# A change to a kernel

A Trainium2 kernel in Tile. Each change is traced through the code before it is run; then its result is given, and at the end why.

## The inputs

From the reference program:

~~~python
kernel_name = 'mk_xattn_seq_d4_seqx_r8_bc9e06'
~~~

The reference program's inputs, by name, type and shape:

~~~text
x: float32 [32, 64, 256]
ctx_2048: float32 [32, 64, 256]
mask_1x1xSxS2_fc1: float32 [1, 1, 64, 64]
mask_Bx1xSxS2_ff1: float32 [32, 1, 64, 64]
L0_xattn_w_qk: float32 [64, 64]
L0_xattn_w_v: float32 [64, 64]
L0_xattn_b_v: float32 [64]
L0_xattn_w_t: float32 [64, 64]
L0_xattn_b_t: float32 [64]
L1_xattn_ln1_s: float32 [256]
L1_xattn_ln1_b: float32 [256]
L1_xattn_w_qkv: float32 [256, 768]
L1_xattn_b_qkv: float32 [768]
L1_xattn_w_ao: float32 [256, 256]
L1_xattn_b_ao: float32 [256]
L1_xattn_ln2_s: float32 [256]
L1_xattn_ln2_b: float32 [256]
L1_xattn_w_q: float32 [256, 256]
L1_xattn_b_q: float32 [256]
L1_xattn_w_kv: float32 [256, 512]
L1_xattn_b_kv: float32 [512]
L1_xattn_w_co: float32 [256, 256]
L1_xattn_b_co: float32 [256]
L1_xattn_ln3_s: float32 [256]
L1_xattn_ln3_b: float32 [256]
L1_xattn_w1: float32 [256, 1024]
L1_xattn_b1: float32 [1024]
L1_xattn_w2: float32 [1024, 256]
L1_xattn_b2: float32 [256]
L2_xattn_ln1_s: float32 [256]
L2_xattn_ln1_b: float32 [256]
L2_xattn_w_qkv: float32 [256, 768]
L2_xattn_b_qkv: float32 [768]
L2_xattn_w_ao: float32 [256, 256]
L2_xattn_b_ao: float32 [256]
L2_xattn_ln2_s: float32 [256]
L2_xattn_ln2_b: float32 [256]
L2_xattn_w_q: float32 [256, 256]
L2_xattn_b_q: float32 [256]
L2_xattn_w_kv: float32 [256, 512]
L2_xattn_b_kv: float32 [512]
L2_xattn_w_co: float32 [256, 256]
L2_xattn_b_co: float32 [256]
L2_xattn_ln3_s: float32 [256]
L2_xattn_ln3_b: float32 [256]
L2_xattn_w1: float32 [256, 1024]
L2_xattn_b1: float32 [1024]
L2_xattn_w2: float32 [1024, 256]
L2_xattn_b2: float32 [256]
L3_xattn_ln1_w: float32 [256]
L3_xattn_ln1_b: float32 [256]
L3_xattn_ln2_w: float32 [256]
L3_xattn_ln2_b: float32 [256]
L3_xattn_maa_x: float32 [256]
L3_xattn_maa_w1: float32 [256, 160]
L3_xattn_maa_w2: float32 [5, 32, 256]
L3_xattn_maa_stack: float32 [5, 256]
L3_xattn_time_decay: float32 [256]
L3_xattn_decay_w1: float32 [256, 64]
L3_xattn_decay_w2: float32 [64, 256]
L3_xattn_faaaa: float32 [32, 8]
L3_xattn_Wr: float32 [256, 256]
L3_xattn_Wk: float32 [256, 256]
L3_xattn_Wv: float32 [256, 256]
L3_xattn_Wg: float32 [256, 256]
L3_xattn_Wo: float32 [256, 256]
L3_xattn_gn_w: float32 [256]
L3_xattn_gn_b: float32 [256]
L3_xattn_ffn_maa_k: float32 [256]
L3_xattn_ffn_maa_r: float32 [256]
L3_xattn_ffn_Wk: float32 [256, 256]
L3_xattn_ffn_Wr: float32 [256, 256]
L3_xattn_ffn_Wv: float32 [256, 256]
~~~

## The kernel

This version passes the check below. Parts that the changes do not touch are left out, as marked.

~~~python
from contextlib import ExitStack
import concourse.bass as bass
import concourse.tile as tile
from concourse import mybir
from concourse.masks import make_identity
from concourse._compat import with_exitstack
PARAMS = (-7.0,-0.2,-4.0,-0.9,0.0,1.0,1.3,6.8,0.4,0.5,1.5,0.8,0.6,1.0,0.4,1.5,1.4,1.1,0.5,0.7,0.7)
(
    L0_AT0, L0_AT1, L0_LOAD, PROJ, CPROJ, PROJ_D, CORE_D, MLP, MLP_S, MLP_D, GAP, MLP_LOAD,
    LEAD, SLOT, START, R1_D, R2, R2_D, F0, F1, F1_D,
) = PARAMS
L0_AT = (L0_AT0, L0_AT1)
FP = mybir.dt.float32
FPR = mybir.dt.float32r
AF = mybir.ActivationFunctionType
ALU = mybir.AluOpType
AX = mybir.AxisListType
B, S, E = 32, 64, 256
T = B * S
P = 128
NG = 4
NT = T // P // NG
GB = B // NG
GR = T // NG
NH, HD = 16, 16
FF = 4 * E
RH, RS = 32, 8
XM = 32
LN_EPS = 1e-5
_VEC_SIZES = [("L0_b_t", 1)]
for _l in ("L1", "L2"):
    _VEC_SIZES += [
        (f"{_l}_{n}", c)
        for n, c in [
            ("ln1_s", 2), ("ln1_b", 2), ("ln2_s", 2), ("ln2_b", 2), ("ln3_s", 2), ("ln3_b", 2),
            ("b_q1", 2), ("b_k1", 2), ("b_v1", 2), ("b_q2", 2), ("b_k2", 2), ("b_v2", 2), ("b1", 8),
        ]
    ]
_VEC_SIZES += [
    (f"L3_{n}", 2)
    for n in (
        "ln1_w", "ln1_b", "ln2_w", "ln2_b", "maa_x", "gn_w", "gn_b", "ffn_maa_k", "ffn_maa_r",
        "time_decay", "faaaa",
    )
] + [("L3_maa_stack", 10)]
VEC = {}
_at = 0
for _n, _c in _VEC_SIZES:
    VEC[_n] = _at
    _at += _c
NVEC = _at
ROWS = ["L1_b_ao", "L1_b_co", "L1_b2", "L2_b_ao", "L2_b_co", "L2_b2", "L0_b_v"]
ROW = {n: i for i, n in enumerate(ROWS)}
W3 = {n: i for i, n in enumerate(["Wk", "Wv", "Wr", "Wg", "Wo", "ffn_Wk", "ffn_Wr", "ffn_Wv"])}
def timed(pieces, t0, t1):
    total, at, out = sum(c for c, _ in pieces) or 1.0, 0.0, []
    for c, piece in pieces:
        out.append((t0 + (t1 - t0) * (at + c / 2) / total, piece))
        at += c
    return out
def emit(*timed_lists):
    for _, piece in sorted((p for ps in timed_lists for p in ps), key=lambda p: p[0]):
        piece()
@with_exitstack
def tile_xattn_stack(ctx: ExitStack, tc: tile.TileContext, a: dict, out: bass.AP):
    nc = tc.nc
    PSUM = bass.MemoryType.PSUM
    const = ctx.enter_context(tc.tile_pool(name="const", bufs=1))
    small = ctx.enter_context(tc.tile_pool(name="small", bufs=4))
    psum = ctx.enter_context(tc.tile_pool(name="psum", bufs=2, space=PSUM))
    dram = ctx.enter_context(tc.tile_pool(name="dram", bufs=2, space=bass.MemoryType.DRAM))
    work = ctx.enter_context(tc.tile_pool(name="work", bufs=2))
    XN, LNT = 2, 4
    BUFS = {"mm": 2, "sc": 2, "tp": 2, "pc": 1, "pd": 1}
    def bank(name, tag="mm"):
        return psum.tile([P, 512], FP, tag=tag, name=name, bufs=BUFS[tag])
# ... lines 77 to 79 left out
    xg = [const.tile([P, NT, E], FP, name=f"x{g}") for g in range(NG)]
    vecs = const.tile([P, NVEC], FP, name="vecs")
    nc.scalar.dma_start(vecs, a["vecs"])
    ident = const.tile([P, P], FP, name="ident")
    make_identity(nc, ident)
    half = const.tile([P, 8], FP, name="half")
    nc.vector.memset(half, -0.5)
    tiny = const.tile([P, 3], FP, name="tiny")
    nc.vector.memset(tiny[:, 0:1], 1e-7)
    nc.vector.memset(tiny[:, 1:2], LN_EPS)
    nc.vector.memset(tiny[:, 2:3], 0.0)
    def vec(name, i=0):
        c = VEC[name] + i
        return vecs[:, c : c + 1]
    def row(name):
        r = const.tile([P, E], FP, tag="row", name=name, bufs=3)
        nc.scalar.dma_start(r, a["rows"][ROW[name]].partition_broadcast(P))
        return r
    def by_batch(ap):
        return ap.rearrange("p (b t) -> p b t", b=GB)
    def layernorm_T(stage, g, u, tag, evac, then=None, btag="mm", xtag="xn", pool=work, bufs=None, step=None):
        assert at_stage[g, u] == stage
        js = range(2 * u, 2 * u + 2)
        stats = small.tile([P, 2, 6], FP, tag="stats", name=f"stats_{tag}_{u}")
        mv = small.tile([P, 2, 2], FP, tag="mv", name=f"mv_{tag}_{u}")
        for i, j in enumerate(js):
            nc.vector.bn_stats(stats[:, i, :], xg[g][:, j, :])
            nc.vector.bn_aggr(mv[:, i, :], stats[:, i, :])
        rstd = small.tile([P, 2], FP, tag="rstd", name=f"rstd_{tag}_{u}")
        nc.gpsimd.tensor_scalar(rstd, mv[:, :, 1], 1.0, LN_EPS, ALU.mult, ALU.add)
        nc.gpsimd.tensor_tensor(rstd, rstd, half[:, :2], ALU.pow)
        nmr = small.tile([P, 2], FP, tag="nmr", name=f"nmr_{tag}_{u}")
        nc.vector.scalar_tensor_tensor(nmr, mv[:, :, 0], -1.0, rstd, ALU.mult, ALU.mult)
        xn = pool.tile([P, 2, E], FP, tag=xtag, name=f"xn_{tag}_{u}", bufs=bufs or XN)
        for i, j in enumerate(js):
            nc.scalar.activation(
                xn[:, i, :], xg[g][:, j, :], AF.Identity, bias=nmr[:, i : i + 1], scale=rstd[:, i : i + 1]
            )
        if then:
            then()
        ps = bank(f"pln_{tag}_{u}", btag).rearrange("p (c t) -> p c t", c=2)
        for c in range(2):
            for i in range(2):
                nc.tensor.transpose(ps[:, c, i * P : (i + 1) * P], xn[:, i, c * P : (c + 1) * P], ident)
        evac(ps)
        if step:
            matrix, evac_step = step
            ps = bank(f"pst_{tag}_{u}", btag).rearrange("p (c t) -> p c t", c=2)
            for c in range(2):
                for i in range(2):
                    nc.tensor.matmul(
                        ps[:, c, i * P : (i + 1) * P], xn[:, i, c * P : (c + 1) * P], matrix,
                        start=True, stop=True,
                    )
            evac_step(ps)
    def split(hi, lo, src):
        nc.scalar.copy(hi, src)
        nc.vector.tensor_tensor(lo, src, hi, ALU.subtract)
    def product(ps, terms):
        n = 3 * len(terms)
        for i, (sta, mov) in enumerate(terms):
            for k, (x, y) in enumerate(((0, 0), (0, 1), (1, 0))):
                at = 3 * i + k
                nc.tensor.matmul(ps, sta[x], mov[y], start=(at == 0), stop=(at == n - 1))
    def project_T(ps, w, cols, src):
        for c in range(2):
            nc.tensor.matmul(ps, w[:, c, cols], src[:, c, :], start=(c == 0), stop=(c == 1))
    at_stage = {}
    def add_to_x(g, u, ps):
        xs = xg[g][:, 2 * u : 2 * u + 2, :]
        nc.vector.tensor_tensor(xs, xs, ps, ALU.add)
        at_stage[g, u] += 1
    def add_row(g, u, r):
        xs = xg[g][:, 2 * u : 2 * u + 2, :]
        nc.gpsimd.tensor_tensor(xs, xs, r.unsqueeze(1).broadcast_to([P, 2, E]), ALU.add)
    def ring(pool, name, shape, n, fill):
        tiles = [pool.tile(shape, FP, name=f"{name}{i}", bufs=1) for i in range(n)]
        for t in tiles:
            fill(t)
        turn, busy = [0], [False] * n
        def take():
            turn[0] += 1
            i = turn[0] % n
            assert not busy[i], name
            busy[i] = True
            def done():
                busy[i] = False
            return tiles[i], done
        return take
    def layer0(pool):
        st = {}
        def weights():
            bd = st["bd"] = pool.tile([P, 4, P], FP, tag="ctxT", name="bd", bufs=1)
            nc.vector.memset(bd, 0.0)
            for h in range(2):
                nc.scalar.dma_start(
                    bd[h * S : (h + 1) * S, :3, h * S : (h + 1) * S], a["l0w"].rearrange("w c o -> c w o")
                )
            ps = bank("pww")
            nc.tensor.matmul(ps[:, :P], bd[:, 0, :], bd[:, 0, :], start=True, stop=True)
            nc.vector.tensor_copy(bd[:, 3, :], ps[:, :P])
            st["bv"] = row("L0_b_v")
        def load(g):
            yg = st[g] = work.tile([P, NT, E], FP, tag="lnT", name=f"y{g}", bufs=LNT)
            for u in range(2):
                js = slice(2 * u, 2 * u + 2)
                nc.sync.dma_start(yg[:, js], y_rows[g][:, js])
                nc.sync.dma_start(xg[g][:, js], x_rows[g][:, js])
        def project(g, u):
            if u == 1 and g + 1 < NG:
                load(g + 1)
            kx = pool.tile([P, 2, E], FP, tag="qT", name=f"kx_{g}_{u}")
            ps = bank(f"pqk_{g}_{u}")
            nc.tensor.matmul(ps, st["bd"][:, 3, :], xg[g][:, 2 * u : 2 * u + 2, :], start=True, stop=True)
            nc.scalar.copy(kx, ps.rearrange("p (j n) -> p j n", j=2))
            st[g, u] = kx, pool.tile([P, 2, E], FP, tag="cT", name=f"d_{g}_{u}", bufs=4)
        def energy(g, j):
            u, v = j // 2, j % 2
            kx, _ = st[g, u]
            rs = small.tile([P, 2, 2], FP, tag="rs", name=f"rs_{g}_{j}")
            nmx = small.tile([P, 2, 2], FP, tag="nmx", name=f"nmx_{g}_{j}")
            att = pool.tile([P, 4, E], FP, tag="s", name=f"att_{g}_{j}", bufs=3)
# ... lines 202 to 220 left out
            xvT = pool.tile([P, 2, 2, S], FP, tag="cn", name=f"xvT_{g}_{j}", bufs=3)
# ... lines 222 to 225 left out
            ri = small.tile([P, 2, 2], FP, tag="ri", name=f"ri_{g}_{j}")
# ... lines 227 to 231 left out
        def values(g, j):
# ... lines 233 to 247 left out
            den = pool.tile([P, E], FP, tag="cn", name=f"den_{g}_{j}", bufs=3)
# ... lines 249 to 252 left out
        def finish(g, u):
            ps = bank(f"pt_{g}_{u}")
            nc.tensor.matmul(ps, st["bd"][:, 2, :], st[g, u][1], start=True, stop=True)
            r = pool.tile([P, 2, E], FP, tag="kT", name=f"r_{g}_{u}", bufs=1)
            nc.scalar.activation(r, ps.rearrange("p (j n) -> p j n", j=2), AF.Relu, bias=vec("L0_b_t"))
            xs = xg[g][:, 2 * u : 2 * u + 2, :]
            nc.gpsimd.tensor_tensor(xs, xs, r, ALU.add)
            at_stage[g, u] = 0
# ... lines 261 to 275 left out
    def attention(stage, key, g, pool, ctx_of, w, mask_of):
        tag = f"{key}{g}"
        st = {"kbd": {}, "vts": {}}
        def start():
            st["hi"] = work.tile([P, 2, GR], FPR, tag="lnT", bufs=LNT, name=f"hi_{tag}")
            st["lo"] = work.tile([P, 2, GR], FPR, tag="lnT", bufs=LNT, name=f"lo_{tag}")
            st["src"] = st["hi"], st["lo"]
            if ctx_of:
                raw = ctx_of(tag)
                hi = work.tile([P, 2, GR], FPR, tag="lnT", bufs=LNT, name=f"chi_{tag}")
                lo = pool.tile([P, 2, GR], FPR, tag="ctxT", name=f"clo_{tag}", bufs=1)
# ... lines 287 to 291 left out
            st["qT"] = pool.tile([P, 2, GR], FP, tag="qT", name=f"qT_{tag}")
            st["kT"] = pool.tile([P, 2, GR], FP, tag="kT", name=f"kT_{tag}", bufs=1)
        def norm(u):
            us = slice(2 * u * P, (2 * u + 2) * P)
            layernorm_T(
                stage, g, u, tag, lambda ps: split(st["hi"][:, :, us], st["lo"][:, :, us], ps),
                lambda: add_row(g, u, w()["row"]),
            )
        def project(ps, col, src):
            wx = w()["x"]
            product(ps, [
                ([wx[:, i, c, col : col + P] for i in range(2)], [src[i][:, c, :] for i in range(2)])
                for c in range(2)
            ])
        def keys(o):
            ps = bank(f"pk_{tag}_{o}")
            project(ps, E + o * P, st["src"])
            nc.scalar.activation(st["kT"][:, o, :], ps, AF.Identity, bias=w()["b"][:, 2 + o : 3 + o])
        def spread(hg):
            st["kbd", hg], st["kdone", hg] = env["kbds"]()
            for h in range(8):
                hs = slice(h * HD, (h + 1) * HD)
                nc.sync.dma_start(
                    st["kbd", hg][hs, :, h % 4, :], st["kT"][hs, :, hg * 2 * P : (hg + 1) * 2 * P]
                )
        def queries(o):
            ps = bank(f"pq_{tag}_{o}")
            project(ps, o * P, (st["hi"], st["lo"]))
            nc.scalar.activation(
                st["qT"][:, o, :], ps, AF.Identity, bias=w()["b"][:, o : o + 1], scale=0.25
            )
        def vals(hg):
            vts, st["vdone", hg] = env["vbds"]()
            st["vts", hg] = vts
# ... lines 326 to 341 left out
        def scores(j):
            kbd, toff = st["kbd", j // 2], (j % 2) * P
            m, n = st["mask"]
            s = st["s", j] = pool.tile([P, 2, NH // 2, S], FP, tag="s", name=f"s_{tag}_{j}", bufs=3)
# ... lines 346 to 359 left out
            mx = small.tile([P, NH], FP, tag="mx", name=f"mx_{tag}_{j}")
# ... lines 361 to 374 left out
        def turn(j, q):
            if q == 0:
                st["pT", j] = pool.tile([P, 8, P], FP, tag="pT", name=f"pT_{tag}_{j}")
            pT = st["pT", j]
            ps = bank(f"ppT_{tag}_{j}_{q}", "tp")
            for i in range(4):
                nc.tensor.transpose(
                    ps[:, i * P : (i + 1) * P],
                    st["s", j][:, q, 2 * i : 2 * i + 2, :].rearrange("p h k -> p (h k)"), ident,
                )
            nc.scalar.activation(pT[:, 4 * q : 4 * q + 4, :].rearrange("p i k -> p (i k)"), ps, AF.Exp)
        def heads(j):
# ... lines 387 to 399 left out
            ri = small.tile([P, NH], FP, tag="ris", name=f"ris_{tag}_{j}")
            nc.vector.reciprocal(ri, pcv[:, :, 16])
            cn = st["cn", j] = pool.tile([P, NH, HD], FP, tag="cn", name=f"cn_{tag}_{j}", bufs=3)
# ... lines 403 to 405 left out
        def turn_back(j):
            ps = bank(f"pcT_{tag}_{j}", "pd")
            for c in range(2):
                nc.tensor.transpose(
                    ps[:, c * P : (c + 1) * P],
                    st["cn", j][:, 8 * c : 8 * c + 8, :].rearrange("p h d -> p (h d)"), ident,
                )
            ct = st["cT", j] = pool.tile([P, 2, 2, P], FPR, tag="cT", name=f"cT_{tag}_{j}", bufs=4)
            split(ct[:, 0], ct[:, 1], ps[:, :E].rearrange("p (c k) -> p c k", c=2))
        def out(j):
            u, v = j // 2, j % 2
            if v == 0:
                st["po"] = bank(f"po_{tag}_{u}").rearrange("p (j n) -> p j n", j=2)
            ct, wo = st["cT", j], w()["o"]
            product(st["po"][:, v], [
                ([ct[:, k, c] for k in range(2)], [wo[:, k, c] for k in range(2)]) for c in range(2)
            ])
            if v == 1:
                add_to_x(g, u, st["po"])
# ... lines 425 to 427 left out
        vs = [(1.3, lambda h=h: vals(h)) for h in range(2)]
        sp = [(0.0, lambda h=h: spread(h)) for h in range(2)]
        if ctx_of:
            proj = [(0.0, start)] + ks + sp[:1] + vs[:1] + ns + qs + sp[1:] + vs[1:]
        else:
            proj = [(0.0, start)] + ns + ks + sp[:1] + qs + vs[:1] + sp[1:] + vs[1:]
        core = []
        for i in range(NT + 3):
# ... lines 436 to 446 left out
    def mlp_half(stage, tag, g, u, w, brow):
        st = {}
        def norm():
            ln = st["ln"] = work.tile([P, 2, 2, 2 * P], FPR, tag="lnT", bufs=LNT, name=f"lnT_{tag}")
            layernorm_T(stage, g, u, tag, lambda ps: split(ln[:, 0], ln[:, 1], ps), lambda: add_row(g, u, brow()))
        def hidden(f2):
            if f2 % 2 == 0:
                st["h", f2 // 2] = work.tile([P, 2, 4, 2 * P], FPR, tag="big", name=f"hT_{tag}_{f2}", bufs=3)
            h = st["h", f2 // 2][:, :, 2 * (f2 % 2) : 2 * (f2 % 2) + 2, :]
            ps = bank(f"pf_{tag}_{f2}").rearrange("p (f t) -> p f t", f=2)
            raw = work.tile([P, 2, 2 * P], FP, tag="xn", name=f"hf_{tag}_{f2}", bufs=XN)
            ln, w1 = st["ln"], w()["w1"]
# ... lines 459 to 464 left out
            for i in range(2):
                nc.scalar.activation(
                    raw[:, i], ps[:, i], AF.Gelu_apprx_tanh, bias=w()["b1"][:, 2 * f2 + i : 2 * f2 + i + 1]
                )
            nc.gpsimd.tensor_scalar(h[:, 0], raw, 1.0, 0.0, ALU.mult, ALU.add)
            nc.vector.tensor_tensor(h[:, 1], raw, h[:, 0], ALU.subtract)
        def out_rows_of(v):
            if v == 0:
                st["ps"] = bank(f"pfo_{tag}", "pc" if g else "mm").rearrange("p (j n) -> p j n", j=2)
            h, w2 = [st["h", i] for i in range(2)], w()["w2"]
            product(st["ps"][:, v], [
                ([h[f // 4][:, k, f % 4, v * P : (v + 1) * P] for k in range(2)], [w2[:, k, f, :] for k in range(2)])
                for f in range(8)
            ])
            if v == 1:
                add_to_x(g, u, st["ps"])
        pieces = [(0.5, norm)]
        pieces += [(1.3, lambda f=f: hidden(f)) for f in range(4)]
        pieces += [(2.6, lambda v=v: out_rows_of(v)) for v in range(2)]
        return pieces
    RB, RR = GB // 2, GR // 2
    def recurrent(n, pool, c3):
        g, u = n // 2, n % 2
        t = f"r{n}"
        st = {}
        mine = slice(n * RB, (n + 1) * RB)
        def flat(ap):
            return ap.rearrange("p c b t -> p (c b t)")
        def both(name, tag="mm"):
            return bank(name, tag).rearrange("p (c t) -> p c t", c=2)
        def tile_(name, bufs=2, shape=None, p=pool, tag=None):
            return p.tile(shape or [P, 2, RR], FP, tag=tag or name, name=f"{name}_{t}", bufs=bufs)
        def norm(key, scale, bias, tag, row_of_state):
            def evac(ps):
                xn = st[key] = pool.tile([P, 2, RR], FP, tag=key, bufs=2, name=f"xn_{tag}")
                for c in range(2):
                    nc.scalar.activation(
                        xn[:, c], ps[:, c], AF.Identity, bias=vec(bias, c), scale=vec(scale, c),
                    )
            def evac_step(ps):
                sx = st["d" + key] = pool.tile([P, 2, RB, S], FP, tag="d" + key, name=f"sx_{tag}", bufs=2)
                for c in range(2):
                    nc.scalar.activation(
                        sx[:, c].rearrange("p b t -> p (b t)"), ps[:, c], AF.Identity,
                        bias=tiny[:, 2:3], scale=vec(scale, c),
                    )
                nc.gpsimd.tensor_tensor(
                    sx[:, :, :, 0], c3["st01"][:, :, mine, row_of_state],
                    st[key].rearrange("p c (b t) -> p c b t", b=RB)[:, :, :, 0], ALU.subtract,
                )
            layernorm_T(
                6 if key == "x" else 7, g, u, tag, evac, None, "tp" if key == "fx" else "sc", "n" + key, pool, 1,
                (c3["step"], evac_step),
            )
        def sx_(key, c):
            return st["d" + key][:, c].rearrange("p b t -> p (b t)")
        def mixed(key, dst, coef):
            for c in range(2):
                nc.vector.scalar_tensor_tensor(
                    dst[:, c], sx_(key, c), vec(coef, c), st[key][:, c], ALU.mult, ALU.add
                )
        def first_mix():
            st["xm"] = tile_("xm", tag="x5", bufs=3)
            mixed("x", st["xm"], "L3_maa_x")
        def maa():
            ps = bank(f"pma_{t}")
            project_T(ps[:, :RR], c3["mw1"], slice(0, P), st["xm"])
            for c in range(2):
                for q in range(4):
                    nc.tensor.matmul(
                        ps[q * XM : (q + 1) * XM, RR : RR + S], c3["mw1"][:, c, P:],
                        st["xm"][:, c, q * S : (q + 1) * S], start=(c == 0), stop=(c == 1),
                    )
            ta = st["ta"] = tile_("ta", 1, [P, RR + S])
            nc.scalar.activation(ta, ps[:, : RR + S], AF.Tanh)
            tb = st["tb"] = tile_("tb", 1, [XM, RR])
            for q in range(4):
                nc.sync.dma_start(tb[:, q * S : (q + 1) * S], ta[q * XM : (q + 1) * XM, RR:])
        def mix(m):
            d = st["x5", m] = tile_(f"x5_{m}", tag="x5", bufs=3)
            ps = both(f"px5_{t}_{m}", "sc")
            lw, rt = (c3["mw2a"], st["ta"]) if m < 4 else (c3["mw2b"], st["tb"])
            part = slice((m % 4) * XM, (m % 4 + 1) * XM)
            for c in range(2):
                nc.tensor.matmul(
                    ps[:, c], lw[part, c * P : (c + 1) * P], rt[part, :RR], start=True, stop=True
                )
            for c in range(2):
                nc.vector.scalar_tensor_tensor(
                    d[:, c], ps[:, c], vec("L3_maa_stack", 2 * m + c), sx_("x", c), ALU.add, ALU.mult
                )
            nc.gpsimd.tensor_tensor(d, d, st["x"], ALU.add)
        def shift_in(dst, src, func=AF.Copy, **kw):
            nc.scalar.activation(
                dst[:, :, :, 1:], src.rearrange("p c (b t) -> p c b t", b=RB)[:, :, :, : S - 1], func, **kw
            )
        def project(w, x, name, tag="mm"):
            ps = both(f"p{name}_{t}", tag)
            for o in range(2):
                project_T(ps[:, o], c3["w3"][:, W3[w]], slice(o * P, (o + 1) * P), x)
            return ps
        def vals():
            vsh, done = c3["vsh"]()
            ps = project("Wv", st["x5", 2], "v")
            shift_in(vsh, ps)
            st["vT"] = tile_("vT")
            nc.scalar.copy(st["vT"], ps)
            st["vd"] = dram.tile([2, P, RR], FP, tag="vd", name=f"vd_{t}")
            nc.sync.dma_start(st["vd"].rearrange("c p t -> p c t"), vsh.rearrange("p c b t -> p c (b t)"))
            done()
        def spread(e):
            v = st["vb", e] = work.tile([P, 4, 2, RR], FP, tag="big", name=f"vb_{t}_{e}", bufs=3)
            src = st["vd"].rearrange("e (i z h) t -> e h i z t", z=2, h=16)[e]
            for h in range(16):
                nc.sync.dma_start(v[h * 8 : (h + 1) * 8], src[h].unsqueeze(0).broadcast_to([RS, 4, 2, RR]))
        def recept():
            st["rT"] = tile_("rT")
            nc.scalar.copy(st["rT"], project("Wr", st["x5", 3], "r"))
        def keys():
            st["ksh"], st["kdone"] = c3["ksh"]()
            ps = project("Wk", st["x5", 0], "k")
            shift_in(st["ksh"], ps)
            st["rk"] = tile_("rk", 1)
            nc.vector.tensor_tensor(st["rk"], ps, st["rT"], ALU.mult)
        def own_term():
            ps = bank(f"pcf_{t}")[:, :RR]
            for c in range(2):
                nc.tensor.matmul(ps, c3["selu"][:, c, :], st["rk"][:, c], start=(c == 0), stop=(c == 1))
            vT = st["vT"]
            nc.vector.tensor_tensor(vT, vT, ps.unsqueeze(1).broadcast_to([P, 2, RR]), ALU.mult)
            st["own"] = vT
        def decay_a():
            ps = bank(f"pdc_{t}")
            for c in range(2):
                for q in range(2):
                    nc.tensor.matmul(
                        ps[q * 64 : (q + 1) * 64, :P], c3["dw1"][:, c, :],
                        st["x5", 1][:, c, q * P : (q + 1) * P], start=(c == 0), stop=(c == 1),
                    )
            dT = st["dT"] = tile_("dT", 1, [64, RR])
            for q in range(2):
                nc.scalar.activation(dT[:, q * P : (q + 1) * P], ps[q * 64 : (q + 1) * 64, :P], AF.Tanh)
        def decay_b():
            st["wsh"], st["wdone"] = c3["wsh"]()
            ps = both(f"pw_{t}")
            for c in range(2):
                nc.tensor.matmul(ps[:, c], c3["dw2"][:, c * P : (c + 1) * P], st["dT"], start=True, stop=True)
            for c in range(2):
                nc.scalar.activation(ps[:, c], ps[:, c], AF.Exp, bias=vec("L3_time_decay", c))
            shift_in(st["wsh"], ps, AF.Exp, scale=-1.0)
        def gate():
            gt = st["gt"] = tile_("gt")
            ps = project("Wg", st["x5", 4], "g")
            nc.scalar.activation(gt, ps, AF.Tanh, scale=0.5)
            nc.vector.scalar_tensor_tensor(gt, gt, 1.0, ps, ALU.add, ALU.mult)
        first = [(0.5, lambda: norm("x", "L3_ln1_w", "L3_ln1_b", t, 1)), (0.0, first_mix), (1.2, maa)]
        first += [(0.85, lambda m=m: mix(m)) for m in (2, 3)]
        first += [(1.7, vals), (0.85, lambda: mix(0)), (1.7, recept), (0.85, lambda: mix(1)), (1.7, keys)]
        first += [(0.85, lambda: mix(4)), (0.5, decay_a), (0.85, decay_b), (0.85, own_term), (1.7, gate)]
        def times(e, x):
            v = st["vb", e].rearrange("p d c t -> p d (c t)")
            x = x.unsqueeze(1).broadcast_to([P, 2, 2 * RR])
            for i in range(2):
                vs = v[:, 2 * i : 2 * i + 2]
                nc.vector.tensor_tensor(vs, vs, x, ALU.mult)
        def outer(e):
            times(e, flat(st["ksh"]))
            for c in range(2):
                nc.scalar.copy(
                    st["vb", e].rearrange("p d c (b t) -> p c d b t", b=RB)[:, c, :, :, 0],
                    c3["s0"][:, c, 4 * e : 4 * e + 4, mine],
                )
            if e == 1:
                st["kdone"]()
        def scan(e):
            v = st["vb", e].rearrange("p d c t -> p d (c t)")
            for d in range(4):
                nc.vector.tensor_tensor_scan(v[:, d], flat(st["wsh"]), v[:, d], 0.0, ALU.mult, ALU.add)
            if e == 1:
                st["wdone"]()
        def read(e):
            times(e, st["rT"].rearrange("p c t -> p (c t)"))
        def over_keys(e):
            if e == 0:
                st["pa"] = both(f"pa_{t}", "pd")
            v = st["vb", e]
            for c in range(2):
                for d in range(4):
                    nc.tensor.matmul(
                        st["pa"][32 * d : 32 * d + 32, e], c3["sel"][:, c, :32], v[:, d, c],
                        start=(c == 0), stop=(c == 1),
                    )
        def norm_a():
            at = st["at"] = tile_("at")
            nc.vector.tensor_tensor(at, st["own"], st["pa"], ALU.add)
            ps = bank(f"pgm_{t}", "pc")[:, :RR]
            for c in range(2):
                nc.tensor.matmul(ps, c3["avg"], at[:, c], start=(c == 0), stop=(c == 1))
            nc.vector.tensor_tensor(at, at, ps.unsqueeze(1).broadcast_to([P, 2, RR]), ALU.subtract)
            st["sq"] = tile_("sq", 1)
            nc.scalar.activation(st["sq"], at, AF.Square)
        def norm_b():
            at, sq = st["at"], st["sq"]
            ps = bank(f"pgv_{t}", "pc")[:, :RR]
            for c in range(2):
                nc.tensor.matmul(ps, c3["avg"], sq[:, c], start=(c == 0), stop=(c == 1))
            nc.scalar.activation(ps, ps, AF.Ln, bias=tiny[:, 1:2])
            nc.scalar.activation(ps, ps, AF.Exp, scale=-0.5)
            gnh = c3["gnh"]
            for c in range(2):
                nc.vector.scalar_tensor_tensor(at[:, c], at[:, c], gnh[:, c : c + 1], ps, ALU.mult, ALU.mult)
                nc.vector.scalar_tensor_tensor(
                    at[:, c], at[:, c], gnh[:, 2 + c : 3 + c], st["gt"][:, c], ALU.add, ALU.mult
                )
        def to_rows(src, w, done, name):
            def part(v):
                if v == 0:
                    st[name] = bank(f"p{name}_{t}", "pc" if w == "Wo" else "tp").rearrange("p (j n) -> p j n", j=2)
                for c in range(2):
                    nc.tensor.matmul(
                        st[name][:, v], src()[:, c, v * P : (v + 1) * P], c3["w3"][:, W3[w], c],
                        start=(c == 0), stop=(c == 1),
                    )
                if v == 1:
                    done(st[name])
            return [(0.85, lambda v=v: part(v)) for v in range(2)]
        second = []
        for i in range(5):
            for k, fn in enumerate((lambda e: (spread(e), outer(e)), scan, read, over_keys)):
                if 0 <= i - k < 2:
                    second.append((0.5, lambda fn=fn, e=i - k: fn(e)))
        second += [(0.5, norm_a), (0.5, norm_b)]
        def done_o(ps):
            add_to_x(g, u, ps)
        second += to_rows(lambda: st["at"], "Wo", done_o, "wo")
        def ff_mix():
            st["xk"] = tile_("xk", 2)
            st["xr"] = tile_("xr", 2)
            mixed("fx", st["xk"], "L3_ffn_maa_k")
            mixed("fx", st["xr"], "L3_ffn_maa_r")
        def ff_key():
            kk = st["kk"] = tile_("kk", 2)
            ps = project("ffn_Wk", st["xk"], "kk", "tp")
            nc.scalar.activation(kk, ps, AF.Relu)
            nc.scalar.activation(kk, kk, AF.Square)
        def done_r(ps):
            st["rr"] = tile_("rr", 2, [P, 2, E])
            nc.scalar.activation(st["rr"], ps, AF.Tanh, scale=0.5)
        def done_v(ps):
            js = slice(2 * u, 2 * u + 2)
            rr = st["rr"]
            nc.vector.scalar_tensor_tensor(rr, rr, 1.0, ps, ALU.add, ALU.mult)
            nc.vector.scalar_tensor_tensor(rr, rr, 0.5, xg[g][:, js, :], ALU.mult, ALU.add)
            nc.sync.dma_start(out_rows[g][:, js, :], rr)
        def ff_norm():
            norm("fx", "L3_ln2_w", "L3_ln2_b", f"f{t}", 0)
        third = [(0.5, ff_norm), (0.0, ff_mix), (1.7, ff_key)]
        third += to_rows(lambda: st["xr"], "ffn_Wr", done_r, "fr")
        third += to_rows(lambda: st["kk"], "ffn_Wv", done_v, "fv")
        return first, second, third
    wts = {}
    with tc.tile_pool(name="lw", bufs=1) as wp, tc.tile_pool(name="lp", bufs=2) as pool:
        m1 = wp.tile([P, S], FP, name="m1")
        n1 = wp.tile([P, S], FP, name="n1")
# ... lines 729 to 731 left out
        def mask_self(tag):
            return (lambda j: m1), (lambda j: n1)
        def mask_cross(g):
            def load(tag):
                m = wp.tile([P, NT, S], FP, tag="m2", name=f"m2_{tag}", bufs=2)
                nc.scalar.dma_start(m, a["m2"].rearrange("(g j p) k -> g p j k", g=NG, p=P)[g])
                n = wp.tile([P, NT, S], FP, tag="n2", name=f"n2_{tag}", bufs=2)
                nc.vector.tensor_scalar(n, m, 10000.0, -10000.0, ALU.mult, ALU.add)
                return (lambda j: m[:, j, :]), (lambda j: n[:, j, :])
            return load
        def blank(t):
            nc.gpsimd.memset(t, 0.0)
        def blank_but_ones(t):
            blank(t)
            for hl in range(2):
                nc.gpsimd.memset(t[hl * S : (hl + 1) * S, :, :, hl * 17 + HD], 1.0)
        env["vbds"] = ring(wp, "vbd", [P, 4, 8, 34], 3, blank_but_ones)
        env["kbds"] = ring(wp, "kbd", [P, 2, 4, GR // 2], 3, blank)
        def bias_row(name, key, bv, wo):
            r = row(key)
            b2 = small.tile([P, 2, 2], FPR, tag="bv", name=f"bv_{name}", bufs=2)
            split(b2[:, 0], b2[:, 1], bv)
            ps = bank(f"p{name}")
            product(ps[:, :E], [
                ([b2[:, k, c : c + 1].broadcast_to([P, P]) for k in range(2)], [wo[:, k, c] for k in range(2)])
                for c in range(2)
            ])
            nc.vector.tensor_tensor(r, r, ps[:, :E], ALU.add)
            return r
        def staged(name, k, parts):
            n = sum(n for _, n in parts)
            raw = work.tile([P, k, n], FP, tag="big", name=f"raw_{name}", bufs=3)
            at = 0
            for key, m in parts:
                nc.sync.dma_start(raw[:, :, at : at + m], a[key].rearrange("(c p) n -> p c n", p=P))
                at += m
            return raw
        def split_weights(w, raw, cols, scale=None, to=None):
            to = to or cols
            for c in range(raw.shape[1]):
                src, hi, lo = raw[:, c, cols], w[:, 0, c, to], w[:, 1, c, to]
                if scale:
                    nc.scalar.activation(hi, src, AF.Identity, bias=tiny[:, 2:3], scale=vec(scale, c))
                    nc.vector.scalar_tensor_tensor(lo, src, vec(scale, c), hi, ALU.mult, ALU.subtract)
                else:
                    split(hi, lo, src)
        def through(name, raw, bias, n):
            ps = bank(f"pb_{name}")
            k = 1 if n == 2 else 2
            q = n // k
            for j in range(q):
                for c in range(2):
                    nc.tensor.matmul(
                        ps[32 * j : 32 * j + 32, : k * P], vec(bias, c).broadcast_to([P, 32]),
                        raw[:, c, j * k * P : (j + 1) * k * P], start=(c == 0), stop=(c == 1),
                    )
            rb = work.tile([P, k * P], FP, tag="xn", name=f"rb_{name}", bufs=XN)
            nc.vector.tensor_copy(rb[: 32 * q], ps[: 32 * q, : k * P])
            b = small.tile([P, n], FP, tag=f"t{n}", name=f"t_{name}", bufs=1)
            turned = dram.tile([q, k * P], FP, tag=f"t{n}", name=f"turned_{name}", bufs=1)
            for j in range(q):
                nc.sync.dma_start(turned[j : j + 1], rb[32 * j : 32 * j + 1])
            nc.sync.dma_start(b, turned.rearrange("j (k p) -> p (j k)", p=P))
            return b
        def load_attention(L, k, parts, wo, norm, folded):
            def go():
                name = f"{L}{k}"
                raw = staged(name, 2, parts + [(wo, E)])
                o = wp.tile([P, 2, 2, E], FPR, tag="wo", name=f"wo_{name}", bufs=2)
                split_weights(o, raw, slice(3 * E, 4 * E), to=slice(0, E))
                b = small.tile([P, 6], FP, tag="b", name=f"b_{name}", bufs=3)
                at = VEC[f"{L}_b_q{k}"]
                ps = through(name, raw, f"{L}_ln{k}_b", folded)
                nc.vector.tensor_tensor(b[:, :folded], vecs[:, at : at + folded], ps[:, :folded], ALU.add)
                if folded < 6:
                    nc.vector.tensor_copy(b[:, folded:], vecs[:, at + folded : at + 6])
                nc.vector.tensor_scalar(b[:, :2], b[:, :2], 0.25, None, ALU.mult)
                x = wp.tile([P, 2, 2, 3 * E], FPR, tag="wx", name=f"wx_{name}", bufs=1)
                split_weights(x, raw, slice(0, folded * P), norm)
                if folded < 6:
                    split_weights(x, raw, slice(folded * P, 3 * E))
                r = bias_row(f"r_{name}", wo.replace("w_", "b_"), b[:, 4:], o)
                wts[L, k] = {"x": x, "o": o, "b": b, "row": r}
            return go
        def load_self(L):
            return load_attention(L, 1, [(f"{L}_wqkv", 3 * E)], f"{L}_w_ao", f"{L}_ln1_s", 6)
        def load_cross(L):
            return load_attention(L, 2, [(f"{L}_w_q", E), (f"{L}_w_kv", 2 * E)], f"{L}_w_co", f"{L}_ln2_s", 2)
        def load_mlp(L):
            def go():
                wts[L, "b2"] = row(f"{L}_b2")
                b = small.tile([P, 8], FP, tag="b1", name=f"b1_{L}", bufs=2)
                raw = staged(f"w1_{L}", 2, [(f"{L}_w1", FF)])
                ps = through(f"w1_{L}", raw, f"{L}_ln3_b", 8)
                nc.vector.tensor_tensor(b, vecs[:, VEC[f"{L}_b1"] : VEC[f"{L}_b1"] + 8], ps[:, :8], ALU.add)
                w1 = work.tile([P, 2, 2, FF], FPR, tag="w1", name=f"w1_{L}", bufs=1)
                split_weights(w1, raw, slice(0, FF), f"{L}_ln3_s")
                raw = staged(f"w2_{L}", 8, [(f"{L}_w2", E)])
                w2 = work.tile([P, 2, 8, E], FPR, tag="w2", name=f"w2_{L}", bufs=1)
                for i in range(2):
                    cs = slice(4 * i, 4 * i + 4)
                    nc.scalar.copy(w2[:, 0, cs], raw[:, cs])
                    nc.vector.tensor_tensor(w2[:, 1, cs], raw[:, cs], w2[:, 0, cs], ALU.subtract)
                wts[L, "m"] = {"w1": w1, "w2": w2, "b1": b}
            return go
        def ctx_of(g):
            def load(tag):
                c = work.tile([P, 2, GR], FP, tag="big", name=f"ctxT_{tag}", bufs=3)
                nc.sync.dma_start(c, a["yT"].rearrange("(c p) t -> p c t", p=P)[:, :, g * GR : (g + 1) * GR])
                return c
            return load
        plan = [timed(layer0(pool), *L0_AT), [(L0_LOAD, load_self("L1"))]]
        late = []
        for i, L in enumerate(("L1", "L2")):
            for k in range(2):
                for g in range(NG):
                    a_ = (3 * i + k, f"{L}{'sc'[k]}", g, pool)
                    if k:
                        proj, core = attention(*a_, ctx_of(g), lambda L=L: wts[L, 2], mask_cross(g))
                    else:
                        proj, core = attention(*a_, None, lambda L=L: wts[L, 1], mask_self)
                    at = (8 + GAP) * i + 4 * k + g
                    p0 = at + PROJ + (CPROJ if k else 0)
                    if g == 0 and (i or k):
                        plan.append([(p0 - 0.001, (load_cross if k else load_self)(L))])
                    plan += [timed(proj, p0, p0 + PROJ_D), timed(core, at, at + CORE_D)]
            at = (8 + GAP) * i + MLP
            for g in range(NG):
                for u in range(2):
                    p = mlp_half(3 * i + 2, f"{L}m{g}{u}", g, u, lambda L=L: wts[L, "m"], lambda L=L: wts[L, "b2"])
                    p = timed(p, at, at + MLP_D)
                    (late if i else plan).append(p)
                    at += MLP_S
            load = at - MLP_S + MLP_D + 0.001 if i == 0 else None
            plan.append([(load, load_mlp("L2"))] if i == 0 else [(MLP_LOAD, load_mlp("L1"))])
        end = max(t for p in plan for t, _ in p)
        late = [q for p in late for q in p]
        tail = [(t - end, f) for t, f in late if t > end]
        emit(*plan, [q for q in late if q[0] <= end])
    with tc.tile_pool(name="r", bufs=2) as pool:
        c3 = {}
        w3 = c3["w3"] = pool.tile([P, 8, 2, E], FP, name="w3_t", bufs=1)
        for i in range(8):
            nc.sync.dma_start(w3[:, i], a["w3"][i].rearrange("(c p) n -> p c n", p=P))
        def load(name, shape, src):
            c3[name] = pool.tile(shape, FP, name=name, bufs=1)
            nc.scalar.dma_start(c3[name], src)
        load("mw1", [P, 2, 5 * XM], a["maa_w1"].rearrange("(c p) n -> p c n", p=P))
        load("mw2a", [P, E], a["maa_w2"][:P])
        load("mw2b", [XM, E], a["maa_w2"][P:])
        load("dw1", [P, 2, 64], a["decay_w1"].rearrange("(c p) n -> p c n", p=P))
        load("dw2", [64, E], a["decay_w2"])
        load("st01", [P, 2, B, 2], a["st01"])
        load("s0", [P, 2, RS, B], a["s0"])
        load("sel", [P, 2, P], a["sel"])
        load("avg", [P, P], a["avg"])
        load("step", [P, P], a["step"])
        selu = c3["selu"] = pool.tile([P, 2, P], FP, name="selu", bufs=1)
        for c in range(2):
            nc.vector.tensor_scalar(selu[:, c], c3["sel"][:, c], vec("L3_faaaa", c), None, ALU.mult)
        gnh = c3["gnh"] = pool.tile([P, 4], FP, name="gnh", bufs=1)
        for i, n in enumerate(("L3_gn_w", "L3_gn_b")):
            nc.vector.tensor_scalar(
                gnh[:, 2 * i : 2 * i + 2], vecs[:, VEC[n] : VEC[n] + 2], 0.5, None, ALU.mult
            )
        for name, n in (("vsh", 2), ("ksh", 2), ("wsh", 2)):
            c3[name] = ring(pool, name, [P, 2, RB, S], n, lambda t: nc.gpsimd.memset(t[:, :, :, 0], 0.0))
        r = [recurrent(n, pool, c3) for n in range(2 * NG)]
        plan = []
        for n, (first, second, third) in enumerate(r):
            at = n * SLOT + START
            plan += [timed(first[:1], at - LEAD, at - LEAD), timed(first[1:], at, at + R1_D)]
            at += R2
            plan += [timed(second, at, at + R2_D)]
            at += R2_D + F0
            plan += [timed(third[:1], at, at), timed(third[1:], at + F1, at + F1 + F1_D)]
        plan.append(tail)
        emit(*plan)
def _laid_out(i):
    import numpy as np
    i = {k.replace("_xattn_", "_"): np.asarray(v) for k, v in i.items()}
    by_pos = np.arange(E).reshape(RH, RS).T.reshape(E)
    w3 = {w: i[f"L3_{w}"].T for w in W3}
    w3["Wv"], w3["Wg"], w3["Wo"] = w3["Wv"][:, by_pos], w3["Wg"][:, by_pos], w3["Wo"][by_pos]
    y = i["ctx_2048"]
    n = {
        "x": i["x"].reshape(T, E),
        "y": y.reshape(T, E),
        "yT": y.reshape(T, E).T,
        "m1": i["mask_1x1xSxS2_fc1"].reshape(S, S),
        "m2": i["mask_Bx1xSxS2_ff1"].reshape(T, S),
        "l0w": np.stack([i["L0_w_qk"], i["L0_w_v"].T, i["L0_w_t"].T]),
        "w3": np.stack([w3[w] for w in W3]),
        "maa_w1": i["L3_maa_w1"],
        "maa_w2": i["L3_maa_w2"].reshape(5 * XM, E),
        "decay_w1": i["L3_decay_w1"],
        "decay_w2": i["L3_decay_w2"],
        "st01": y[:, :2].reshape(B, 2, 2, P).transpose(3, 2, 0, 1),
        "s0": y[:, 2 : 2 + RS].reshape(B, 2, P, RS).transpose(2, 1, 3, 0),
    }
    p, m = np.arange(P)[:, None], np.arange(P)[None, :]
    n["sel"] = np.stack([(c * 16 + p // RS == m % RH) for c in range(2)], 1).astype(np.float32)
    n["avg"] = (p % RH == m % RH).astype(np.float32) / RS
    n["step"] = ((p + 1 == m) & (m % S > 0)).astype(np.float32) - (p == m)
    def by_parity(v):
        return v.reshape(*v.shape[:-1], NH // 2, 2, HD).swapaxes(-3, -2).reshape(v.shape)
    vecs = {"L0_b_t": np.concatenate([i["L0_b_t"]] * 2)}
    for l in ("L1", "L2"):
        w, b = i[f"{l}_w_qkv"], i[f"{l}_b_qkv"]
        n[f"{l}_wqkv"] = np.concatenate([w[:, : 2 * E], by_parity(w[:, 2 * E :])], 1)
        vecs[f"{l}_b_q1"], vecs[f"{l}_b_k1"], vecs[f"{l}_b_v1"] = b[:E], b[E : 2 * E], by_parity(b[2 * E :])
        w, b = i[f"{l}_w_kv"], i[f"{l}_b_kv"]
        n[f"{l}_w_kv"] = np.concatenate([w[:, :E], by_parity(w[:, E:])], 1)
        vecs[f"{l}_b_q2"], vecs[f"{l}_b_k2"], vecs[f"{l}_b_v2"] = i[f"{l}_b_q"], b[:E], by_parity(b[E:])
        for k in ("w_ao", "w_q", "w_co", "w1", "w2"):
            n[f"{l}_{k}"] = i[f"{l}_{k}"]
        for k in ("w_ao", "w_co"):
            n[f"{l}_{k}"] = by_parity(i[f"{l}_{k}"].T).T
    given = {
        **i, **vecs, "L3_maa_stack": i["L3_maa_stack"].reshape(-1), "L3_faaaa": i["L3_faaaa"].reshape(-1),
        "L3_gn_w": i["L3_gn_w"][by_pos], "L3_gn_b": i["L3_gn_b"][by_pos],
    }
    n["vecs"] = np.concatenate([given[k].reshape(-1, P) for k, _ in _VEC_SIZES]).T
    rows = {**i, "L0_b_v": np.concatenate([i["L0_b_v"]] * 4)}
    n["rows"] = np.stack([rows[k] for k in ROWS])
    return {k: np.ascontiguousarray(v) for k, v in n.items()}
def kernel(**inputs):
    import concourse.bacc as bacc
    from concourse.bass_utils import run_bass_kernel_spmd
    nc = bacc.Bacc("TRN2", target_bir_lowering=False, num_devices=1)
    arrays, aps = {}, {}
    for name, v in _laid_out(inputs).items():
        arrays[f"in_{name}_dram"] = v
        aps[name] = nc.dram_tensor(f"in_{name}_dram", v.shape, mybir.dt.from_np(v.dtype), kind="ExternalInput").ap()
    out = nc.dram_tensor("out_0_dram", (T, E), FP, kind="ExternalOutput").ap()
    with tile.TileContext(nc, schedule_with_timeline_sim=True) as tc:
        tile_xattn_stack(tc, aps, out)
    r = run_bass_kernel_spmd(nc, [arrays], core_ids=[0])
    return r.results[0]["out_0_dram"].reshape(B, S, E)
~~~

## The check

Each version is built for the chip and then run in the instruction-level simulator with its race detector on. The run must end, and the outputs must be finite and agree with the reference within bounds. A version can fail by a data race, a semaphore race, a deadlock, NaN or inf, wrong values, a read of memory that it has not written, or a refusal by the build. The simulator fills memory that was never written with NaN and refuses most reads of bytes that still belong to an earlier tile. Tile gives a tile its slot at its first write; tiles of one tag take their slots in the order in which the code first writes them, while other ready work may be reordered; a deadlock over slots is found when the kernel is built.

## Change 1, to the kernel above

~~~diff
--- before.py
+++ after.py
@@ -42,7 +42,7 @@
         "ln1_w", "ln1_b", "ln2_w", "ln2_b", "maa_x", "gn_w", "gn_b", "ffn_maa_k", "ffn_maa_r",
         "time_decay", "faaaa",
     )
-] + [("L3_maa_stack", 10)]
+]
 VEC = {}
 _at = 0
 for _n, _c in _VEC_SIZES:
@@ -527,33 +527,32 @@
             st["xm"] = tile_("xm", tag="x5", bufs=3)
             mixed("x", st["xm"], "L3_maa_x")
         def maa():
-            ps = bank(f"pma_{t}")
-            project_T(ps[:, :RR], c3["mw1"], slice(0, P), st["xm"])
-            for c in range(2):
-                for q in range(4):
-                    nc.tensor.matmul(
-                        ps[q * XM : (q + 1) * XM, RR : RR + S], c3["mw1"][:, c, P:],
-                        st["xm"][:, c, q * S : (q + 1) * S], start=(c == 0), stop=(c == 1),
-                    )
-            ta = st["ta"] = tile_("ta", 1, [P, RR + S])
-            nc.scalar.activation(ta, ps[:, : RR + S], AF.Tanh)
-            tb = st["tb"] = tile_("tb", 1, [XM, RR])
-            for q in range(4):
-                nc.sync.dma_start(tb[:, q * S : (q + 1) * S], ta[q * XM : (q + 1) * XM, RR:])
-        def mix(m):
-            d = st["x5", m] = tile_(f"x5_{m}", tag="x5", bufs=3)
-            ps = both(f"px5_{t}_{m}", "sc")
-            lw, rt = (c3["mw2a"], st["ta"]) if m < 4 else (c3["mw2b"], st["tb"])
-            part = slice((m % 4) * XM, (m % 4 + 1) * XM)
-            for c in range(2):
-                nc.tensor.matmul(
-                    ps[:, c], lw[part, c * P : (c + 1) * P], rt[part, :RR], start=True, stop=True
-                )
-            for c in range(2):
-                nc.vector.scalar_tensor_tensor(
-                    d[:, c], ps[:, c], vec("L3_maa_stack", 2 * m + c), sx_("x", c), ALU.add, ALU.mult
-                )
-            nc.gpsimd.tensor_tensor(d, d, st["x"], ALU.add)
+            ta, st["tadone"] = c3["ta"]()
+            st["ta"] = ta
+            for i0, n in ((0, 2), (2, 1)):
+                ps = bank(f"pma_{t}_{i0}").rearrange("p (i t) -> p i t", i=2)
+                for i in range(n):
+                    project_T(ps[:, i], c3["mw1"], slice((i0 + i) * P, (i0 + i + 1) * P), st["xm"])
+                for h in range(n):
+                    rows = slice(h * S, h * S + XM)
+                    nc.scalar.activation(ta[rows, i0 : i0 + n], ps[rows, :n], AF.Tanh)
+        def mix(i):
+            ms = ((2, 3), (0, 1), (4,))[i]
+            pss = [both(f"px5_{t}_{m}", "sc") for m in ms]
+            for c in range(2):
+                for h in range(2):
+                    rows = slice(h * S, (h + 1) * S)
+                    if h < len(ms):
+                        nc.tensor.matmul(
+                            pss[h][:, c], c3["mw2"][rows, i, c * P : (c + 1) * P],
+                            st["ta"][rows, i], start=True, stop=True,
+                        )
+            if i == 2:
+                st["tadone"]()
+            for m, ps in zip(ms, pss):
+                d = st["x5", m] = tile_(f"x5_{m}", tag="x5", bufs=3)
+                nc.vector.tensor_tensor(flat(d.unsqueeze(2)), ps.rearrange("p c t -> p (c t)"), flat(st["dx"]), ALU.mult)
+                nc.gpsimd.tensor_tensor(d, d, st["x"], ALU.add)
         def shift_in(dst, src, func=AF.Copy, **kw):
             nc.scalar.activation(
                 dst[:, :, :, 1:], src.rearrange("p c (b t) -> p c b t", b=RB)[:, :, :, : S - 1], func, **kw
@@ -617,16 +616,12 @@
             ps = project("Wg", st["x5", 4], "g")
             nc.scalar.activation(gt, ps, AF.Tanh, scale=0.5)
             nc.vector.scalar_tensor_tensor(gt, gt, 1.0, ps, ALU.add, ALU.mult)
-        first = [(0.5, lambda: norm("x", "L3_ln1_w", "L3_ln1_b", t, 1)), (0.0, first_mix), (1.2, maa)]
-        first += [(0.85, lambda m=m: mix(m)) for m in (2, 3)]
-        first += [(1.7, vals), (0.85, lambda: mix(0)), (1.7, recept), (0.85, lambda: mix(1)), (1.7, keys)]
-        first += [(0.85, lambda: mix(4)), (0.5, decay_a), (0.85, decay_b), (0.85, own_term), (1.7, gate)]
+        first = [(0.5, lambda: norm("x", "L3_ln1_w", "L3_ln1_b", t, 1)), (0.0, first_mix), (2.6, maa)]
+        first += [(0.85, lambda: mix(0)), (1.7, vals), (0.85, lambda: mix(1)), (1.7, recept), (1.7, keys)]
+        first += [(0.5, lambda: mix(2)), (0.5, decay_a), (0.85, decay_b), (0.85, own_term), (1.7, gate)]
         def times(e, x):
             v = st["vb", e].rearrange("p d c t -> p d (c t)")
-            x = x.unsqueeze(1).broadcast_to([P, 2, 2 * RR])
-            for i in range(2):
-                vs = v[:, 2 * i : 2 * i + 2]
-                nc.vector.tensor_tensor(vs, vs, x, ALU.mult)
+            nc.vector.tensor_tensor(v, v, x.unsqueeze(1).broadcast_to([P, 4, 2 * RR]), ALU.mult)
         def outer(e):
             times(e, flat(st["ksh"]))
             for c in range(2):
@@ -876,9 +871,8 @@
         def load(name, shape, src):
             c3[name] = pool.tile(shape, FP, name=name, bufs=1)
             nc.scalar.dma_start(c3[name], src)
-        load("mw1", [P, 2, 5 * XM], a["maa_w1"].rearrange("(c p) n -> p c n", p=P))
-        load("mw2a", [P, E], a["maa_w2"][:P])
-        load("mw2b", [XM, E], a["maa_w2"][P:])
+        load("mw1", [P, 2, 3 * P], a["maa_w1"].rearrange("(c p) n -> p c n", p=P))
+        load("mw2", [P, 3, E], a["maa_w2"].rearrange("i p n -> p i n"))
         load("dw1", [P, 2, 64], a["decay_w1"].rearrange("(c p) n -> p c n", p=P))
         load("dw2", [64, E], a["decay_w2"])
         load("st01", [P, 2, B, 2], a["st01"])
@@ -896,6 +890,7 @@
             )
         for name, n in (("vsh", 2), ("ksh", 2), ("wsh", 2)):
             c3[name] = ring(pool, name, [P, 2, RB, S], n, lambda t: nc.gpsimd.memset(t[:, :, :, 0], 0.0))
+        c3["ta"] = ring(pool, "ta", [P, 3, RR], 1, lambda t: nc.gpsimd.memset(t, 1.0))
         r = [recurrent(n, pool, c3) for n in range(2 * NG)]
         plan = []
         for n, (first, second, third) in enumerate(r):
@@ -922,13 +917,17 @@
         "m2": i["mask_Bx1xSxS2_ff1"].reshape(T, S),
         "l0w": np.stack([i["L0_w_qk"], i["L0_w_v"].T, i["L0_w_t"].T]),
         "w3": np.stack([w3[w] for w in W3]),
-        "maa_w1": i["L3_maa_w1"],
-        "maa_w2": i["L3_maa_w2"].reshape(5 * XM, E),
         "decay_w1": i["L3_decay_w1"],
         "decay_w2": i["L3_decay_w2"],
         "st01": y[:, :2].reshape(B, 2, 2, P).transpose(3, 2, 0, 1),
         "s0": y[:, 2 : 2 + RS].reshape(B, 2, P, RS).transpose(2, 1, 3, 0),
     }
+    n["maa_w1"], n["maa_w2"] = np.zeros((E, 3, 2, S), np.float32), np.zeros((3, 2, S, E), np.float32)
+    for at, ms in enumerate(((2, 3), (0, 1), (4,))):
+        for h, m in enumerate(ms):
+            n["maa_w1"][:, at, h, :XM] = i["L3_maa_w1"][:, m * XM : (m + 1) * XM]
+            n["maa_w2"][at, h, :XM], n["maa_w2"][at, h, XM] = i["L3_maa_w2"][m], i["L3_maa_stack"][m]
+    n["maa_w1"], n["maa_w2"] = n["maa_w1"].reshape(E, 3 * P), n["maa_w2"].reshape(3, P, E)
     p, m = np.arange(P)[:, None], np.arange(P)[None, :]
     n["sel"] = np.stack([(c * 16 + p // RS == m % RH) for c in range(2)], 1).astype(np.float32)
     n["avg"] = (p % RH == m % RH).astype(np.float32) / RS
@@ -948,7 +947,7 @@
         for k in ("w_ao", "w_co"):
             n[f"{l}_{k}"] = by_parity(i[f"{l}_{k}"].T).T
     given = {
-        **i, **vecs, "L3_maa_stack": i["L3_maa_stack"].reshape(-1), "L3_faaaa": i["L3_faaaa"].reshape(-1),
+        **i, **vecs, "L3_faaaa": i["L3_faaaa"].reshape(-1),
         "L3_gn_w": i["L3_gn_w"][by_pos], "L3_gn_b": i["L3_gn_b"][by_pos],
     }
     n["vecs"] = np.concatenate([given[k].reshape(-1, P) for k, _ in _VEC_SIZES]).T
~~~

### Trace

1. Hunks in order.
- `_VEC_SIZES` loses `L3_maa_stack`; `NVEC` shrinks by 10.
- `maa` takes `ta` from a new ring, uses two "mm" banks viewed [P,2,256], and writes Tanh into 32-row bands; `tb` and its four DMAs go.
- `mix(i)` handles pairs of m with one "sc" bank per m, 64-row matmuls from `mw2`, one `tensor_tensor`, and "x5" tiles (bufs=3).
- `first` is reordered, with three `mix` calls.
- `times` becomes one instruction over [P,4,512].
- Loads: `mw1` [P,2,384] and `mw2` [P,3,256] replace `mw1`, `mw2a`, `mw2b`.
- Ring `ta` [P,3,RR], one tile, memset to 1.0.
- The host pads `maa_w1` and `maa_w2` and puts `L3_maa_stack` in row XM; `given` drops the override.

2. Constants: GR=512, RR=256, RB=4, S=64, XM=32. The only `vec("L3_maa_stack", ...)` was in the old `mix`. The entry stood last, so no other `VEC` column moves, and host and device build from the same `_VEC_SIZES`.

3. Host layout. `maa_w1` (E,3,2,64) flattens to column at·128 + h·64 + k, with m's 32 columns at k<32. `maa_w2` (3,2,64,E) flattens to row h·64+k: rows 0..31 hold `L3_maa_w2[m]`, row 32 holds `L3_maa_stack[m]`, the rest zero. The old code reshaped these inputs to (5·XM, E) and to 10 columns of 128, which fits [m] giving (32,256) and 256 values. `"i p n -> p i n"` gives `mw2[p, i, n]`, matching the tile.

4. Does `maa` write every row that carries weight? `project_T` gives `ps[:, i]` = columns (i0+i)·128.. of `mw1` against `xm`, 256 columns, partition h·64+k.
- Trip (0,2): h=0 writes `ta[0:32, 0:2]`, h=1 writes `ta[64:96, 0:2]`. Slot 0 holds m=2 low and m=3 high; slot 1 holds m=0 and m=1.
- Trip (2,1): `ps[:, 0]` only; h=0 writes `ta[0:32, 2:3]` from `ps[0:32, :1]`, which is m=4. `ps[:, 1]` is unwritten and unread.
The loop over h runs to n, which equals the number of ms in each slot: 2, 2, 1. Every needed band is written.

5. PSUM bits in those banks. The Trainium skill (PSUM — Partial Sum Buffer) states that a first matmul clears the written-bits of the whole bank but no data, and that matmuls complete in program order. Group i=0 runs c=0 and c=1 before group i=1 starts, so the clear hits a finished sum. Activations start at partitions 0 and 64, same partitions in and out.

6. The bias row. Rows 32..63 and 96..127 of `ta` are written only by `nc.gpsimd.memset(t, 1.0)` in `ring`, before any `recurrent` piece is emitted. Activations never touch them, so they stay 1.0 over all eight n. The matmul over 64 rows gives Σ tanh·w2 + 1·stack + 31 × (1·0). That equals the old `ps + vec(...)`, and no unwritten byte is read. The name `ta0` with bufs=1 is a single tile; the old tag "ta" is gone.

7. Ring assertion. With n=1, `take` asserts not busy. `tadone` is called in `mix(2)`. `first[1:]` spans at..at+1.5 with SLOT=1.0. Costs: 0, 2.6, 0.85, 1.7, 0.85, 1.7, 1.7, 0.5, 0.5, 0.85, 0.85, 1.7 sum to 13.8.
- `first_mix` 0; `maa` 1.5·1.3/13.8=0.141; `mix(0)` 0.329; `vals` 0.467; `mix(1)` 0.606; `recept` 0.745; `keys` 0.929.
- `mix(2)` 1.5·9.65/13.8=1.049; `decay_a` 1.103; `decay_b` 1.177; `own_term` 1.269; `gate` 1.408.
The next `maa` is at 1.141, after 1.049, so the assertion holds. The matmuls reading `ta` are traced before the overwrite, and Tile orders that write after them.

8. Do the "x5" slots suffice? `mix(0)` makes x5_2 and x5_3; `mix(1)` makes x5_0 and x5_1; `mix(2)` makes x5_4. First-write order with last readers, for item n:
- xm(n) at 0, last read `maa` 0.141.
- x5_2 at 0.329, read by `vals` 0.467.
- x5_3 at 0.329, read by `recept` 0.745.
- x5_0 at 0.606, read by `keys` 0.929.
- x5_1 at 0.606, read by `decay_a` 1.103.
- xm(n+1) at 1.0, read at 1.141.
- x5_4 at 1.049, read by `gate` 1.408.
At 0.606 x5_3, x5_0, x5_1 fill three slots; xm and x5_2 are done. At 1.0 x5_1 and xm(n+1) are live; 1.049 adds x5_4: three. At 1.329 x5_4(n), x5_2(n+1), x5_3(n+1): three. At 1.606 x5_4(n) is gone since 1.408. The traced order never needs a fourth slot.

9. "sc" banks, bufs=2. `mix(0)` and `mix(1)` now hold both at once. Other users in this phase are `norm("x")`, whose two banks are each evacuated inside the same piece, and `mix(2)`, which takes one bank. Both `mix` banks are read by the vector multiplies in the same piece, and those need only the x5 slots of step 8. The traced order is therefore runnable. Could reordering hand out a slot out of turn? Tiles of one tag are first written in code order, so each wait points at readers traced earlier. "mm" likewise: two banks in `maa`, each drained at once.

10. Row tiles. The Trainium skill (PSUM — Partial Sum Buffer) warns that two matmuls from different row tiles must not write one bank together. Order in `mix(0)`: (c0,h0)→`pss[0]`, (c0,h1)→`pss[1]`, (c1,h0)→`pss[0]`, (c1,h1)→`pss[1]`. Rows 0..63 always write `pss[0]`, rows 64..127 always `pss[1]`, two live tiles and so two banks. Across pieces a bank is re-entered only after its vector reader releases it. Stationary and moving both start at partition 0 or both at 64, a legal tile position. Output is 256 fp32 columns with `start=True, stop=True`.

11. The new multiply. `d.unsqueeze(2)` is [P,2,1,256]; `flat` gives [P,512]. `ps` flattens to 512 contiguous columns, both halves written by c=0,1. `st["dx"]` is written by `evac_step` under `"d" + key` with key "x", shape [P,2,4,64], flat 512 in (c b t) order, matching (c t). One PSUM input, one SBUF input, SBUF output. Its last reader is now `mix(2)` at 1.049; dx(n+2) is written at 2−LEAD=1.6, within bufs=2, and the same holds for `st["x"]`.

12. `times`. `v` is [P,4,512], `x` broadcasts with step 0 over 4. In place with identical patterns, both SBUF inputs from partition 0. The Trainium skill does not say that 2048 elements over two free dims is too many, and its VectorE page times `tensor_tensor` at N=2048. Callers pass `flat(ksh)` and flattened `rT`, each [P,512].

13. Moved readers. `keys` reads `rT` from `recept` (earlier) and x5_0. `decay_a` reads x5_1, `gate` x5_4; each is made before. `ksh` is taken at 0.929, released in `outer(1)` within at+0.8..1.4 after the take of the same n: `second` costs total 6.7, `outer(0)` at 0.8+0.6·0.25/6.7=0.822.

14. That figure needs checking: `outer(0)` at 0.822 would precede `keys` at 0.929. The PARAMS order is recounted: LEAD=0.6, SLOT=1.0, START=0.4, R1_D=1.5, R2=1.4, R2_D=1.1. So `outer(0)` is at 1.4+1.1·0.25/6.7=1.441, after `gate` at 1.408. `outer(1)` at 1.523 frees `ksh` before the take of n+2 at 2.929; `wsh` and `vsh` also hold with two tiles. With LEAD=0.6, dx(n+2) is written at 1.4, still after 1.049. Steps 7 and 8 used the right SLOT and R1_D.

15. Space in pool "r", per partition. Added: `mw1` 3072, `mw2` 3072, `ta0` 3072 = 9216. Removed: `mw1` 1280, `mw2a` 1024, `mw2b` 1024, `ta` 1280, `tb` 1024 = 5632. Growth is 3584 bytes. No exact total is formed here. The removed DMAs carried only `ta`→`tb`, which nothing reads now.

16. Weighing. No certain fault appeared. The riskiest new access is the pair of row-tiled matmuls, closed by `pss = [both(...) for m in ms]`; next is the ones row, closed by the ring's memset. Residual risks are 3.5 KiB more SBUF and the fully used "sc" and "x5" slots. The version should pass.

Verdict before the run: it passes the check (chance of passing: 77 in 100).

### Result

The version passed the check. It also gave the right result on a Trainium2 chip.

## Why change 1 passed

A near version failed with a data race:

~~~text
PsumBankConflict: PSUM bank conflict (core 0): PE WRITE(px5_r0_4_10108) and the earlier PE WRITE(px5_r0_4_10108) both use PSUM bank 4, partitions 0-31, and nothing orders them: the earlier instruction is PE instruction #5328 and engine PE is only synchronized with PE instructions through #5279. PSUM collision: two Tensor Engine matmuls from different row tiles (stationary operands at SBUF partitions 0 and 64, tiling mode 64x128) write the same PSUM bank quadrant (partitions 0-127 and 0-127) without ordering. The PE array runs different row tiles of one tiling mode concurrently; on trn2 this is NRT error 1004 (PSUM_COLLISION) at 4 or more fp32 columns per matmul and silently wrong sums at 1-2 [cut]
~~~

From that version to this one:

~~~diff
--- before.py
+++ after.py
@@ -534,5 +534,5 @@
                 for i in range(n):
                     project_T(ps[:, i], c3["mw1"], slice((i0 + i) * P, (i0 + i + 1) * P), st["xm"])
-                for h in range(2):
+                for h in range(n):
                     rows = slice(h * S, h * S + XM)
                     nc.scalar.activation(ta[rows, i0 : i0 + n], ps[rows, :n], AF.Tanh)
@@ -543,7 +543,7 @@
                 for h in range(2):
                     rows = slice(h * S, (h + 1) * S)
-                    if len(ms) == 2 or h == c:
+                    if h < len(ms):
                         nc.tensor.matmul(
-                            pss[h % len(ms)][:, c], c3["mw2"][rows, i, c * P : (c + 1) * P],
+                            pss[h][:, c], c3["mw2"][rows, i, c * P : (c + 1) * P],
                             st["ta"][rows, i], start=True, stop=True,
                         )
@@ -924,5 +924,5 @@
     }
     n["maa_w1"], n["maa_w2"] = np.zeros((E, 3, 2, S), np.float32), np.zeros((3, 2, S, E), np.float32)
-    for at, ms in enumerate(((2, 3), (0, 1), (4, 4))):
+    for at, ms in enumerate(((2, 3), (0, 1), (4,))):
         for h, m in enumerate(ms):
             n["maa_w1"][:, at, h, :XM] = i["L3_maa_w1"][:, m * XM : (m + 1) * XM]
~~~

The most fragile place is the 64-row matmuls in `mix`. The message gives the rule: matmuls from different row tiles of one tiling mode can run at the same time, so they must not write one bank × quadrant without ordering, and queue order does not give that ordering.

The near version had `if len(ms) == 2 or h == c` and `pss[h % len(ms)]`. For `ms = (4,)`, `pss` holds one bank and `h % 1` is 0. So (c=0, h=0) took rows 0..63 and (c=1, h=1) took rows 64..127, and both wrote `pss[0]` on all 128 partitions. That is the pair in the message: `px5_r0_4` twice, bank 4, stationary operands at partitions 0 and 64. Their columns differ, 0..255 and 256..511, which does not help, because the rule is per bank and quadrant.

This version has `if h < len(ms)` and `pss[h]`. For m=4 both matmuls use rows 0..63, one row tile. For the pairs, h=0 writes only `pss[0]` and h=1 only `pss[1]`, made by `pss = [both(...) for m in ms]`: two live tiles, two banks. The chip run gave the right result.

The trace in hindsight. Step 10 decided it: each row tile keeps its own bank. It ran `mix(0)` only; the one-bank case `mix(2)`, where the near version failed, was not run by hand, though `h < len(ms)` keeps it on rows 0..63.

Step 11, "2−LEAD=1.6": LEAD=0.6, so 1.4. Step 13, "0.822": R2=1.4 and R2_D=1.1 give 1.441. Step 14 corrected both.

The pass settles the SBUF growth, the "sc" and "x5" slots, and the one-instruction `times`.

To carry over. When matmuls are split over row tiles (operands at partitions 0 and 64), list the bank each one writes for every group size, the odd last group included. Row tiles of one tiling mode whose writes would share a bank × quadrant need a PSUM tile each, or something that orders them; disjoint columns of one bank are not enough.
